# A change to a kernel

A Trainium2 kernel in raw Bass. Each change is traced through the code before it is run; then its result is given, and at the end why.

## The inputs

From the reference program:

~~~python
kernel_name = 'mk_dlrm_tower_d1_rec_r8_1a3c7e'
~~~

The reference program's inputs, by name, type and shape:

~~~text
dense_ctx: float32 [1024, 16]
ids: int32 [1024, 32]
tbl_0: float32 [12500, 64]
tbl_1: float32 [1000, 64]
tbl_2: float32 [1250, 64]
tbl_3: float32 [12500, 64]
tbl_4: float32 [1250, 64]
tbl_5: float32 [1250, 64]
tbl_6: float32 [125000, 64]
tbl_7: float32 [1250, 64]
tbl_8: float32 [1250, 64]
tbl_9: float32 [1250, 64]
tbl_10: float32 [1250, 64]
tbl_11: float32 [1250, 64]
tbl_12: float32 [1250, 64]
tbl_13: float32 [125000, 64]
tbl_14: float32 [12500, 64]
tbl_15: float32 [1250, 64]
tbl_16: float32 [125000, 64]
tbl_17: float32 [1250, 64]
tbl_18: float32 [1250, 64]
tbl_19: float32 [1000, 64]
tbl_20: float32 [12500, 64]
tbl_21: float32 [12500, 64]
tbl_22: float32 [12500, 64]
tbl_23: float32 [1000, 64]
tbl_24: float32 [1250, 64]
tbl_25: float32 [1250, 64]
tbl_26: float32 [12500, 64]
tbl_27: float32 [1000, 64]
tbl_28: float32 [1000, 64]
tbl_29: float32 [1000, 64]
tbl_30: float32 [1250, 64]
tbl_31: float32 [1250, 64]
W_top1: float32 [512, 512]
b_top1: float32 [512]
W_top2: float32 [512, 256]
b_top2: float32 [256]
W_top3: float32 [256, 1]
L0_rec_kernel: float32 [64, 496, 64]
~~~

## The kernel

This version passes the check below.

~~~python
import concourse.bass as bass
from concourse import mybir
from contextlib import ExitStack
BATCH, FIELDS, EMBED, DENSE = 1024, 32, 64, 16
H1, H2 = 512, 256
P = 128
PAIRS = FIELDS * (FIELDS - 1) // 2
HALVES = 2
HB = BATCH // HALVES
BT = HB // P
PACKS = FIELDS // 2
TILE_SUMS = P // 2
ZT = H1 // P
RAW = 8
XRING = 20
TRING = 3
PRING = 10
BURST = 4
KLOADS = ((1, 3), (4, 5), (6, 7), (8, 9), (10, 11), (12, 13), (14, 15))
UNITS = [(k, m) for k in range(1, PACKS) for m in range(k + k % 2)]
NU = len(UNITS)
UNIT_COLS = [EMBED if k == m else P for k, m in UNITS]
UNIT_COL = [sum(UNIT_COLS[:u]) for u in range(NU)]
KCOLS = sum(UNIT_COLS)
SUMS = [(u, n) for u, (k, m) in enumerate(UNITS) for n in range(1 if k == m else 2)]
NS = len(SUMS)
def z_slot(s):
    return s // TILE_SUMS, s % 4, s % TILE_SUMS // 4
BURSTS = [list(range(v, v + BURST)) for v in range(0, HALVES * NU, BURST)]
NB = len(BURSTS)
def packs_due(b):
    if b >= NB:
        return []
    top = [v // NU * PACKS + UNITS[v % NU][0] for v in (BURSTS[b][0] - 1, BURSTS[b][-1]) if v >= 0]
    return list(range(top[0] + 1 if len(top) > 1 else 0, top[-1] + 1))
def phases():
    out, at, flat = [], 0, [(h, s) for h in range(HALVES) for s in range(NS)]
    for b in range(NB + 2):
        ready = min(b, NB) * BURST
        phase = []
        while at < len(flat) and flat[at][0] * NU + SUMS[flat[at][1]][0] < ready:
            phase.append(flat[at])
            at += 1
            if flat[at - 1][1] % TILE_SUMS == TILE_SUMS - 1 or flat[at - 1][1] == NS - 1:
                break
        out.append(phase)
    return out
PHASES = phases()
while not PHASES[-1]:
    PHASES.pop()
PHASES_TO = {(h, s): sum(bool(q) for q in PHASES[:b + 1]) for b, phase in enumerate(PHASES) for h, s in phase}
UNIT_SUMMED = [PHASES_TO[v // NU, max(s for s, (u, _) in enumerate(SUMS) if u == v % NU)] for v in range(HALVES * NU)]
LAST_SUM = [min(NS, (t + 1) * TILE_SUMS) - 1 for t in range(ZT)]
PIECES = 4
MLP_AFTER = {NB // 2 + 2 + piece: piece for piece in range(PIECES)}
PIECE_BANKS = (2, 2, 2, 1)
PER_HALF = sum(PIECE_BANKS)
def piece_count(h, piece):
    return h * PER_HALF + sum(PIECE_BANKS[:piece + 1])
def turns():
    out = []
    for b, burst in enumerate(BURSTS):
        out += [("unit", v) for v in burst]
        if b in MLP_AFTER:
            out.append(("piece", (0, MLP_AFTER[b])))
    return out + [("piece", (1, piece)) for piece in range(PIECES)]
TURNS = turns()
TURN_OF = {who: a for a, who in enumerate(TURNS)}
def build(nc, ids, tables, kmat, dense, w1, b1, w2, b2, w3, sel, sel_dense, ident, y):
    fp32, i32 = mybir.dt.float32, mybir.dt.int32
    ALU, ACT = mybir.AluOpType, mybir.ActivationFunctionType
    ctx = ExitStack()
    with ctx:
        def sb(name, shape, dt=fp32):
            return ctx.enter_context(nc.sbuf_tensor(name, shape, dt))
        def sem(name):
            return ctx.enter_context(nc.semaphore(name))
        ids_sb = sb("ids_sb", [P, BATCH // P, FIELDS], i32)
        ident_sb = sb("ident_sb", [P, P])
        sel_sb = sb("sel_sb", [P, 62])
        sel_dense_sb = sb("sel_dense_sb", [P, 4, 32])
        w1_sb = sb("w1_sb", [P, ZT, H1])
        w2_sb = sb("w2_sb", [P, H1 // P, H2])
        w3_sb = sb("w3_sb", [P, H2 // P])
        b1_sb = sb("b1_sb", [P, H1 // P])
        b2_sb = sb("b2_sb", [P, H2 // P])
        dense_sb = sb("dense_sb", [P, BATCH])
        k_sb = sb("k_sb", [P, KCOLS])
        raw = sb("raw", [P, RAW, BT, 2, EMBED])
        xt = sb("xt", [P, XRING, HB])
        prod = sb("prod", [P, PRING, 2, HB])
        zt = sb("zt", [P, ZT, HB])
        h1 = sb("h1", [P, H1 // P, HB])
        h2 = sb("h2", [P, H2 // P, HB])
        y_sb = sb("y_sb", [1, BATCH])
        t_ps = ctx.enter_context(nc.psum_tensor("t_ps", [P, TRING, 2, HB], fp32))
        prep_ps = ctx.enter_context(nc.psum_tensor("prep_ps", [P, HB], fp32))
        z_ps = ctx.enter_context(nc.psum_tensor("z_ps", [P, HB], fp32))
        ids_in, ident_in, sel_in, weights_in = sem("ids_in"), sem("ident_in"), sem("sel_in"), sem("weights_in")
        k_in = [sem(f"k_in{n}") for n in range(len(KLOADS))]
        gathered = [sem(f"gathered{s}") for s in range(RAW)]
        transposed, x_copied = sem("transposed"), sem("x_copied")
        t_done, prod_done, summed, z_copied = sem("t_done"), sem("prod_done"), sem("summed"), sem("z_copied")
        layer_done, layer_copied, y_stored = sem("layer_done"), sem("layer_copied"), sem("y_stored")
        block = ctx.enter_context(nc.Block())
        def half_unit(v):
            h, u = divmod(v, NU)
            k, m = UNITS[u]
            return h, u, k, m
        @block.sync
        def _(sp):
            sp.dma_start(ids_sb[:], ids).then_inc(ids_in, 16)
            sp.dma_start(ident_sb[:], ident).then_inc(ident_in, 16)
            for n, (first, last) in enumerate(KLOADS):
                us = [u for u, (k, _) in enumerate(UNITS) if first <= k <= last]
                begin, end = UNIT_COL[us[0]], UNIT_COL[us[-1]] + UNIT_COLS[us[-1]]
                sp.dma_start(k_sb[:, begin:end], kmat[:, begin:end]).then_inc(k_in[n], 16)
        @block.gpsimd
        def _(pool):
            pool.wait_ge(ids_in, 16)
            for p in range(HALVES * PACKS):
                h, k = divmod(p, PACKS)
                if p >= RAW:
                    pool.wait_ge(transposed, p - RAW + 1)
                for f in range(2):
                    for t in range(BT):
                        nc.gpsimd.indirect_dma_start(
                            raw[:, p % RAW, t, f, :], None, tables[2 * k + f],
                            bass.IndirectOffsetOnAxis(ap=ids_sb[:, h * BT + t, 2 * k + f:2 * k + f + 1], axis=0),
                        ).then_inc(gathered[p % RAW], 16)
        @block.scalar
        def _(act):
            act.dma_start(sel_sb[:], sel).then_inc(sel_in, 16)
            act.dma_start(sel_dense_sb[:], sel_dense).then_inc(sel_in, 16)
            act.dma_start(dense_sb[:], dense).then_inc(sel_in, 16)
            for dst, src in ((w1_sb, w1), (w2_sb, w2), (w3_sb, w3), (b1_sb, b1), (b2_sb, b2)):
                act.dma_start(dst[:], src).then_inc(weights_in, 16)
            def copy_x(p):
                act.wait_ge(transposed, p + 1)
                if p >= XRING:
                    act.wait_ge(prod_done, NU)
                nc.scalar.activation(xt[:, p % XRING, :], prep_ps[:], ACT.Copy).then_inc(x_copied, 1)
            def copy_z(h, t):
                act.wait_ge(summed, PHASES_TO[h, LAST_SUM[t]])
                if h:
                    act.wait_ge(layer_done, piece_count(0, 1))
                nc.scalar.activation(zt[:, t, :], z_ps[:], ACT.Copy).then_inc(z_copied, 1)
            def copy_layer(h, piece):
                slot = TURN_OF["piece", (h, piece)] % TRING
                if h == 0 and piece == 0:
                    act.wait_ge(weights_in, 80)
                for n in range(PIECE_BANKS[piece]):
                    act.wait_ge(layer_done, piece_count(h, piece) - PIECE_BANKS[piece] + n + 1)
                    if piece < 2:
                        m = 2 * piece + n
                        nc.scalar.activation(h1[:, m, :], t_ps[:, slot, n, :], ACT.Relu,
                                             bias=b1_sb[:, m:m + 1]).then_inc(layer_copied, 1)
                    elif piece == 2:
                        nc.scalar.activation(h2[:, n, :], t_ps[:, slot, n, :], ACT.Relu,
                                             bias=b2_sb[:, n:n + 1]).then_inc(layer_copied, 1)
                    else:
                        nc.scalar.activation(y_sb[:, h * HB:(h + 1) * HB], t_ps[0:1, slot, 0, :],
                                             ACT.Copy).then_inc(layer_copied, 1)
                if piece == PIECES - 1:
                    act.wait_ge(layer_copied, piece_count(h, piece))
                    act.dma_start(y[:, h * HB:(h + 1) * HB], y_sb[:, h * HB:(h + 1) * HB]).then_inc(y_stored, 16)
            for p in packs_due(0):
                copy_x(p)
            for b in range(len(PHASES)):
                if b in MLP_AFTER:
                    copy_layer(0, MLP_AFTER[b])
                for p in packs_due(b + 1):
                    copy_x(p)
                for h, s in PHASES[b]:
                    if s in LAST_SUM:
                        copy_z(h, LAST_SUM.index(s))
            for piece in range(PIECES):
                copy_layer(1, piece)
            act.wait_ge(y_stored, 16 * HALVES)
        @block.vector
        def _(dve):
            def multiply(v):
                h, u, k, m = half_unit(v)
                slot, own = TURN_OF["unit", v] % TRING, v % PRING
                here = (h * PACKS + k) % XRING
                dve.wait_ge(x_copied, h * PACKS + k + 1)
                if v >= PRING:
                    dve.wait_ge(summed, UNIT_SUMMED[v - PRING])
                dve.wait_ge(t_done, v + 1)
                if m < k:
                    nc.vector.tensor_tensor(prod[:, own], t_ps[:, slot],
                                            xt[:, here:here + 1, :].broadcast_to([P, 2, HB]),
                                            ALU.mult).then_inc(prod_done, 1)
                else:
                    before = (h * PACKS + k - 1) % XRING
                    nc.vector.tensor_tensor(prod[EMBED:P, own, 0, :], t_ps[EMBED:P, slot, 0, :],
                                            xt[EMBED:P, before, :], ALU.mult)
                    nc.vector.tensor_tensor(prod[0:EMBED, own, 0, :], t_ps[0:EMBED, slot, 1, :],
                                            xt[0:EMBED, here, :], ALU.mult).then_inc(prod_done, 1)
            for v in range(HALVES * NU):
                multiply(v)
        @block.tensor
        def _(pe):
            def take_turn(a):
                if a >= TRING:
                    kind, who = TURNS[a - TRING]
                    if kind == "unit":
                        pe.wait_ge(prod_done, who + 1)
                    else:
                        pe.wait_ge(layer_copied, piece_count(*who))
                return a % TRING
            def transform(v):
                h, u, k, m = half_unit(v)
                slot = take_turn(TURN_OF["unit", v])
                pe.wait_ge(x_copied, h * PACKS + (k if m == k else m) + 1)
                if h == 0 and any(u == UNITS.index((first, 0)) for first, _ in KLOADS):
                    pe.wait_ge(k_in[[first for first, _ in KLOADS].index(k)], 16)
                cols = slice(UNIT_COL[u], UNIT_COL[u] + UNIT_COLS[u])
                if m < k:
                    x = (h * PACKS + m) % XRING
                    nc.tensor.matmul(t_ps[:, slot, 0, :], k_sb[0:EMBED, cols], xt[0:EMBED, x, :], start=True, stop=True)
                    nc.tensor.matmul(t_ps[:, slot, 1, :], k_sb[EMBED:P, cols], xt[EMBED:P, x, :],
                                     start=True, stop=True).then_inc(t_done, 1)
                else:
                    xa, xb = ((h * PACKS + kk) % XRING for kk in (k - 1, k))
                    nc.tensor.matmul(t_ps[EMBED:P, slot, 0, :], k_sb[0:EMBED, cols], xt[0:EMBED, xa, :],
                                     start=True, stop=True)
                    nc.tensor.matmul(t_ps[0:EMBED, slot, 1, :], k_sb[EMBED:P, cols], xt[EMBED:P, xb, :],
                                     start=True, stop=True).then_inc(t_done, 1)
            def transpose_pack(p):
                pe.wait_ge(gathered[p % RAW], 128 * (p // RAW + 1))
                if p:
                    pe.wait_ge(x_copied, p)
                for t in range(BT):
                    last = nc.tensor.transpose(prep_ps[:, t * P:(t + 1) * P], raw[:, p % RAW, t, :, :], ident_sb[:])
                last.then_inc(transposed, 1)
            def feature_sums(phase):
                h, s = phase[-1]
                pe.wait_ge(prod_done, h * NU + SUMS[s][0] + 1)
                for h, s in phase:
                    u, n = SUMS[s]
                    tile, group, pos = z_slot(s)
                    if s % TILE_SUMS == 0 and h * ZT + tile:
                        pe.wait_ge(z_copied, h * ZT + tile)
                    last_tile = tile == ZT - 1
                    last = nc.tensor.matmul(z_ps[32 * group:32 * group + 32, :], sel_sb[:, 30 - 2 * pos:62 - 2 * pos],
                                            prod[:, (h * NU + u) % PRING, n, :], start=(pos == 0),
                                            stop=(pos == 15 and not last_tile))
                if s == NS - 1:
                    for group in range(4):
                        last = nc.tensor.matmul(z_ps[32 * group:32 * group + 32, :], sel_dense_sb[:, group, :],
                                                dense_sb[:, h * HB:(h + 1) * HB], start=False, stop=True)
                last.then_inc(summed, 1)
            def layer(h, piece):
                slot = take_turn(TURN_OF["piece", (h, piece)])
                if piece == 0:
                    pe.wait_ge(z_copied, (h + 1) * ZT)
                    if h == 0:
                        pe.wait_ge(weights_in, 80)
                if piece < 2:
                    for n in range(2):
                        m = 2 * piece + n
                        for t in range(ZT):
                            last = nc.tensor.matmul(t_ps[:, slot, n, :], w1_sb[:, t, m * P:(m + 1) * P], zt[:, t, :],
                                                    start=(t == 0), stop=(t == ZT - 1))
                        last.then_inc(layer_done, 1)
                elif piece == 2:
                    for n in range(2):
                        for t in range(H1 // P):
                            if n == 0:
                                pe.wait_ge(layer_copied, h * PER_HALF + t + 1)
                            last = nc.tensor.matmul(t_ps[:, slot, n, :], w2_sb[:, t, n * P:(n + 1) * P], h1[:, t, :],
                                                    start=(t == 0), stop=(t == H1 // P - 1))
                        last.then_inc(layer_done, 1)
                else:
                    for t in range(H2 // P):
                        pe.wait_ge(layer_copied, h * PER_HALF + H1 // P + t + 1)
                        last = nc.tensor.matmul(t_ps[0:1, slot, 0, :], w3_sb[:, t:t + 1], h2[:, t, :],
                                                start=(t == 0), stop=(t == H2 // P - 1))
                    last.then_inc(layer_done, 1)
            pe.wait_ge(ident_in, 16)
            for p in packs_due(0):
                transpose_pack(p)
            pe.wait_ge(sel_in, 48)
            for b in range(len(PHASES)):
                if b < NB:
                    for v in BURSTS[b]:
                        transform(v)
                if b in MLP_AFTER:
                    layer(0, MLP_AFTER[b])
                for p in packs_due(b + 1):
                    transpose_pack(p)
                if PHASES[b]:
                    feature_sums(PHASES[b])
            for piece in range(PIECES):
                layer(1, piece)
def kernel(dense_ctx, ids, W_top1, b_top1, W_top2, b_top2, W_top3, L0_rec_kernel, **tables):
    import numpy as np
    import concourse.bacc as bacc
    from concourse.bass_utils import run_bass_kernel_spmd
    def pair(i, j):
        return i * (2 * FIELDS - 1 - i) // 2 + (j - i - 1)
    k_epf = np.ascontiguousarray(np.asarray(L0_rec_kernel).transpose(2, 1, 0))
    w1 = np.asarray(W_top1)
    kmat = np.zeros((P, KCOLS), k_epf.dtype)
    w1_rows = np.zeros((ZT, P, H1), w1.dtype)
    sel = np.zeros((P, 62), np.float32)
    sel[:EMBED, 30] = 1
    sel[EMBED:, 31] = 1
    sel_dense = np.zeros((P, 4, 32), np.float32)
    for u, (k, m) in enumerate(UNITS):
        col = UNIT_COL[u]
        if m < k:
            for a in range(2):
                for c in range(2):
                    kmat[a * EMBED:(a + 1) * EMBED, col + c * EMBED:col + (c + 1) * EMBED] = \
                        k_epf[:, pair(2 * m + a, 2 * k + c)]
        else:
            kmat[:EMBED, col:col + EMBED] = k_epf[:, pair(2 * k - 2, 2 * k - 1)]
            kmat[EMBED:, col:col + EMBED] = k_epf[:, pair(2 * k, 2 * k + 1)].T
    for s, (u, n) in enumerate(SUMS):
        k, m = UNITS[u]
        tile, group, pos = z_slot(s)
        row = 32 * group + 2 * pos
        for c in range(2):
            p = pair(2 * m + n, 2 * k + c) if m < k else (pair(2 * k, 2 * k + 1), pair(2 * k - 2, 2 * k - 1))[c]
            w1_rows[tile, row + c] = w1[p]
    for d in range(DENSE):
        group, r = divmod(d, 4)
        sel_dense[d, group, 28 + r] = 1
        w1_rows[ZT - 1, 32 * group + 28 + r] = w1[PAIRS + d]
    dense = np.zeros((P, BATCH), np.asarray(dense_ctx).dtype)
    dense[:DENSE] = np.asarray(dense_ctx).T
    def tiles(a):
        a = np.asarray(a)
        return np.ascontiguousarray(a.reshape(-1, P, a.shape[1]).transpose(1, 0, 2))
    arrays = {
        "ids": np.ascontiguousarray(np.asarray(ids).reshape(BATCH // P, P, FIELDS).transpose(1, 0, 2)),
        "kmat": kmat,
        "dense": dense,
        "w1": np.ascontiguousarray(w1_rows.transpose(1, 0, 2)),
        "b1": np.ascontiguousarray(np.asarray(b_top1).reshape(-1, P).T),
        "w2": tiles(W_top2),
        "b2": np.ascontiguousarray(np.asarray(b_top2).reshape(-1, P).T),
        "w3": np.ascontiguousarray(np.asarray(W_top3).reshape(-1, P).T),
        "sel": sel,
        "sel_dense": sel_dense,
        "ident": np.eye(P, dtype=np.float32),
    }
    for f in range(FIELDS):
        arrays[f"tbl_{f}"] = np.ascontiguousarray(tables[f"tbl_{f}"])
    nc = bacc.Bacc("TRN2", target_bir_lowering=False, num_devices=1)
    aps = {n: nc.dram_tensor(n, a.shape, mybir.dt.from_np(a.dtype), kind="ExternalInput").ap()
           for n, a in arrays.items()}
    y = nc.dram_tensor("y", (1, BATCH), mybir.dt.float32, kind="ExternalOutput").ap()
    build(nc, tables=[aps.pop(f"tbl_{f}") for f in range(FIELDS)], y=y, **aps)
    r = run_bass_kernel_spmd(nc, [arrays], core_ids=[0])
    return r.results[0]["y"].reshape(BATCH, 1)
~~~

## The check

Each version is built for the chip and then run in the instruction-level simulator with its race detector on. The run must end, and the outputs must be finite and agree with the reference within bounds. A version can fail by a data race, a semaphore race, a deadlock, NaN or inf, wrong values, a read of memory that it has not written, or a refusal by the build. The simulator fills memory that was never written with NaN and refuses most reads of bytes that still belong to an earlier tile. The race detector takes semaphore waits and drains, with what follows from them, as order. Queue order serves between TensorE's matmuls and transposes, except in the row-tile case below; on another engine it does not order a compute instruction's write after an earlier compute instruction's read, whatever the distance. It also counts as data races, when nothing orders them, two engines on one PSUM bank and 32-partition quadrant, reads included; two matmuls from different row tiles of one tiling mode into one bank and quadrant; and two Pool instructions in which different Q7 cores both read or both write the same 16 partitions, the cores being counted from each operand's start partition. A wait on an engine's compute instruction covers its earlier compute instructions. Most reads of SBUF or PSUM bytes last written under another tensor's name are refused, padding included.

## Change 1, to the kernel above

~~~diff
--- before.py
+++ after.py
@@ -5,65 +5,61 @@
 H1, H2 = 512, 256
 P = 128
 PAIRS = FIELDS * (FIELDS - 1) // 2
-HALVES = 2
-HB = BATCH // HALVES
-BT = HB // P
+QUARTERS = 4
+QB = BATCH // QUARTERS
+BT = QB // P
 PACKS = FIELDS // 2
-TILE_SUMS = P // 2
-ZT = H1 // P
-RAW = 8
-XRING = 20
+W = 2 * QB
+ZT = 2
+RAW = 16
+XRING = 2 * PACKS
 TRING = 3
-PRING = 10
+PRING = 8
 BURST = 4
-KLOADS = ((1, 3), (4, 5), (6, 7), (8, 9), (10, 11), (12, 13), (14, 15))
-UNITS = [(k, m) for k in range(1, PACKS) for m in range(k + k % 2)]
+UNITS = [(k, tuple(range(m, min(m + 2, k)))) for k in range(1, PACKS) for m in range(0, k, 2)]
 NU = len(UNITS)
-UNIT_COLS = [EMBED if k == m else P for k, m in UNITS]
-UNIT_COL = [sum(UNIT_COLS[:u]) for u in range(NU)]
-KCOLS = sum(UNIT_COLS)
-SUMS = [(u, n) for u, (k, m) in enumerate(UNITS) for n in range(1 if k == m else 2)]
-NS = len(SUMS)
-def z_slot(s):
-    return s // TILE_SUMS, s % 4, s % TILE_SUMS // 4
-BURSTS = [list(range(v, v + BURST)) for v in range(0, HALVES * NU, BURST)]
-NB = len(BURSTS)
+NB = NU // BURST
+TILE_BURSTS = NB // ZT
+PACK_COL = [P * (k * (k - 1) // 2) + EMBED * (k // 2) for k in range(PACKS + 1)]
+KCOLS = PACK_COL[PACKS]
+def weight_cols(k, m):
+    begin = PACK_COL[k] + P * m
+    return slice(begin, begin + (EMBED if m == k else P))
+def burst_sums(b):
+    sums = [(u, n) for u in range(b * BURST, (b + 1) * BURST) for n in range(2)]
+    return sorted(sums, key=lambda un: un[1] == 1 and len(UNITS[un[0]][1]) == 1)
+Z_SLOT = {un: (b // TILE_BURSTS, at % 4, 2 * (b % TILE_BURSTS) + at // 4)
+          for b in range(NB) for at, un in enumerate(burst_sums(b))}
+FREE = [Z_SLOT[u, 1] for u, (_, ms) in enumerate(UNITS) if len(ms) == 1]
+FREE_GROUPS = sorted({(t, g) for t, g, _ in FREE})
 def packs_due(b):
-    if b >= NB:
+    q, at = divmod(b, NB)
+    if q >= QUARTERS:
         return []
-    top = [v // NU * PACKS + UNITS[v % NU][0] for v in (BURSTS[b][0] - 1, BURSTS[b][-1]) if v >= 0]
-    return list(range(top[0] + 1 if len(top) > 1 else 0, top[-1] + 1))
-def phases():
-    out, at, flat = [], 0, [(h, s) for h in range(HALVES) for s in range(NS)]
-    for b in range(NB + 2):
-        ready = min(b, NB) * BURST
-        phase = []
-        while at < len(flat) and flat[at][0] * NU + SUMS[flat[at][1]][0] < ready:
-            phase.append(flat[at])
-            at += 1
-            if flat[at - 1][1] % TILE_SUMS == TILE_SUMS - 1 or flat[at - 1][1] == NS - 1:
-                break
-        out.append(phase)
-    return out
-PHASES = phases()
-while not PHASES[-1]:
-    PHASES.pop()
-PHASES_TO = {(h, s): sum(bool(q) for q in PHASES[:b + 1]) for b, phase in enumerate(PHASES) for h, s in phase}
-UNIT_SUMMED = [PHASES_TO[v // NU, max(s for s, (u, _) in enumerate(SUMS) if u == v % NU)] for v in range(HALVES * NU)]
-LAST_SUM = [min(NS, (t + 1) * TILE_SUMS) - 1 for t in range(ZT)]
+    last = UNITS[at * BURST + BURST - 1][0]
+    due = [k for k in range(PACKS) if k <= last and (at == 0 or k > UNITS[at * BURST - 1][0])]
+    if at == 0 and q:
+        due = due[2:]
+    due = [q * PACKS + k for k in due]
+    if at == NB - 1 and q < QUARTERS - 1:
+        due += [(q + 1) * PACKS, (q + 1) * PACKS + 1]
+    return due
 PIECES = 4
-MLP_AFTER = {NB // 2 + 2 + piece: piece for piece in range(PIECES)}
+PIECE_BURST = 2
 PIECE_BANKS = (2, 2, 2, 1)
-PER_HALF = sum(PIECE_BANKS)
-def piece_count(h, piece):
-    return h * PER_HALF + sum(PIECE_BANKS[:piece + 1])
+PER_QUARTER = sum(PIECE_BANKS)
+def piece_after(b):
+    q, at = divmod(b, NB)
+    return (q - 1, at - PIECE_BURST) if q and 0 <= at - PIECE_BURST < PIECES else None
+def piece_count(q, piece):
+    return q * PER_QUARTER + sum(PIECE_BANKS[:piece + 1])
 def turns():
     out = []
-    for b, burst in enumerate(BURSTS):
-        out += [("unit", v) for v in burst]
-        if b in MLP_AFTER:
-            out.append(("piece", (0, MLP_AFTER[b])))
-    return out + [("piece", (1, piece)) for piece in range(PIECES)]
+    for b in range(QUARTERS * NB):
+        out += [("unit", b * BURST + n) for n in range(BURST)]
+        if piece_after(b):
+            out.append(("piece", piece_after(b)))
+    return out + [("piece", (QUARTERS - 1, piece)) for piece in range(PIECES)]
 TURNS = turns()
 TURN_OF = {who: a for a, who in enumerate(TURNS)}
 def build(nc, ids, tables, kmat, dense, w1, b1, w2, b2, w3, sel, sel_dense, ident, y):
@@ -78,8 +74,8 @@
         ids_sb = sb("ids_sb", [P, BATCH // P, FIELDS], i32)
         ident_sb = sb("ident_sb", [P, P])
         sel_sb = sb("sel_sb", [P, 62])
-        sel_dense_sb = sb("sel_dense_sb", [P, 4, 32])
-        w1_sb = sb("w1_sb", [P, ZT, H1])
+        sel_dense_sb = sb("sel_dense_sb", [P, len(FREE_GROUPS), 32])
+        w1_sb = sb("w1_sb", [P, 2 * ZT, H1])
         w2_sb = sb("w2_sb", [P, H1 // P, H2])
         w3_sb = sb("w3_sb", [P, H2 // P])
         b1_sb = sb("b1_sb", [P, H1 // P])
@@ -87,117 +83,123 @@
         dense_sb = sb("dense_sb", [P, BATCH])
         k_sb = sb("k_sb", [P, KCOLS])
         raw = sb("raw", [P, RAW, BT, 2, EMBED])
-        xt = sb("xt", [P, XRING, HB])
-        prod = sb("prod", [P, PRING, 2, HB])
-        zt = sb("zt", [P, ZT, HB])
-        h1 = sb("h1", [P, H1 // P, HB])
-        h2 = sb("h2", [P, H2 // P, HB])
+        xt = sb("xt", [P, XRING, QB])
+        prod = sb("prod", [P, PRING, 4, QB])
+        zt = sb("zt", [P, ZT, W])
+        h1 = sb("h1", [P, H1 // P, QB])
+        h2 = sb("h2", [P, H2 // P, QB])
         y_sb = sb("y_sb", [1, BATCH])
-        t_ps = ctx.enter_context(nc.psum_tensor("t_ps", [P, TRING, 2, HB], fp32))
-        prep_ps = ctx.enter_context(nc.psum_tensor("prep_ps", [P, HB], fp32))
-        z_ps = ctx.enter_context(nc.psum_tensor("z_ps", [P, HB], fp32))
+        t_ps = ctx.enter_context(nc.psum_tensor("t_ps", [P, TRING, 4, QB], fp32))
+        prep_ps = ctx.enter_context(nc.psum_tensor("prep_ps", [P, 2, QB], fp32))
+        z_ps = ctx.enter_context(nc.psum_tensor("z_ps", [P, W], fp32))
         ids_in, ident_in, sel_in, weights_in = sem("ids_in"), sem("ident_in"), sem("sel_in"), sem("weights_in")
-        k_in = [sem(f"k_in{n}") for n in range(len(KLOADS))]
+        k_in = [sem(f"k_in{k}") for k in range(PACKS)]
         gathered = [sem(f"gathered{s}") for s in range(RAW)]
         transposed, x_copied = sem("transposed"), sem("x_copied")
         t_done, prod_done, summed, z_copied = sem("t_done"), sem("prod_done"), sem("summed"), sem("z_copied")
         layer_done, layer_copied, y_stored = sem("layer_done"), sem("layer_copied"), sem("y_stored")
         block = ctx.enter_context(nc.Block())
-        def half_unit(v):
-            h, u = divmod(v, NU)
-            k, m = UNITS[u]
-            return h, u, k, m
         @block.sync
         def _(sp):
             sp.dma_start(ids_sb[:], ids).then_inc(ids_in, 16)
-            sp.dma_start(ident_sb[:], ident).then_inc(ident_in, 16)
-            for n, (first, last) in enumerate(KLOADS):
-                us = [u for u, (k, _) in enumerate(UNITS) if first <= k <= last]
-                begin, end = UNIT_COL[us[0]], UNIT_COL[us[-1]] + UNIT_COLS[us[-1]]
-                sp.dma_start(k_sb[:, begin:end], kmat[:, begin:end]).then_inc(k_in[n], 16)
+            sp.dma_start(sel_sb[:], sel).then_inc(sel_in, 16)
+            sp.dma_start(sel_dense_sb[:], sel_dense).then_inc(sel_in, 16)
+            for k in range(1, PACKS):
+                if k >= 4:
+                    sp.wait_ge(transposed, k - 3)
+                cols = slice(PACK_COL[k], PACK_COL[k + 1])
+                sp.dma_start(k_sb[:, cols], kmat[:, cols]).then_inc(k_in[k], 16)
         @block.gpsimd
         def _(pool):
             pool.wait_ge(ids_in, 16)
-            for p in range(HALVES * PACKS):
-                h, k = divmod(p, PACKS)
+            for p in range(QUARTERS * PACKS):
+                q, k = divmod(p, PACKS)
                 if p >= RAW:
                     pool.wait_ge(transposed, p - RAW + 1)
                 for f in range(2):
                     for t in range(BT):
                         nc.gpsimd.indirect_dma_start(
                             raw[:, p % RAW, t, f, :], None, tables[2 * k + f],
-                            bass.IndirectOffsetOnAxis(ap=ids_sb[:, h * BT + t, 2 * k + f:2 * k + f + 1], axis=0),
+                            bass.IndirectOffsetOnAxis(ap=ids_sb[:, q * BT + t, 2 * k + f:2 * k + f + 1], axis=0),
                         ).then_inc(gathered[p % RAW], 16)
         @block.scalar
         def _(act):
-            act.dma_start(sel_sb[:], sel).then_inc(sel_in, 16)
-            act.dma_start(sel_dense_sb[:], sel_dense).then_inc(sel_in, 16)
+            act.dma_start(ident_sb[:], ident).then_inc(ident_in, 16)
             act.dma_start(dense_sb[:], dense).then_inc(sel_in, 16)
-            for dst, src in ((w1_sb, w1), (w2_sb, w2), (w3_sb, w3), (b1_sb, b1), (b2_sb, b2)):
-                act.dma_start(dst[:], src).then_inc(weights_in, 16)
+            def load_weights():
+                for dst, src in ((w1_sb, w1), (w2_sb, w2), (w3_sb, w3), (b1_sb, b1), (b2_sb, b2)):
+                    act.dma_start(dst[:], src).then_inc(weights_in, 16)
             def copy_x(p):
                 act.wait_ge(transposed, p + 1)
                 if p >= XRING:
-                    act.wait_ge(prod_done, NU)
-                nc.scalar.activation(xt[:, p % XRING, :], prep_ps[:], ACT.Copy).then_inc(x_copied, 1)
-            def copy_z(h, t):
-                act.wait_ge(summed, PHASES_TO[h, LAST_SUM[t]])
-                if h:
-                    act.wait_ge(layer_done, piece_count(0, 1))
+                    act.wait_ge(prod_done, (p // PACKS - 1) * NU)
+                nc.scalar.activation(xt[:, p % XRING, :], prep_ps[:, p % 2, :], ACT.Copy).then_inc(x_copied, 1)
+            def copy_z(q, t):
+                act.wait_ge(summed, q * NB + (t + 1) * TILE_BURSTS)
+                if q:
+                    act.wait_ge(layer_done, piece_count(q - 1, 1))
                 nc.scalar.activation(zt[:, t, :], z_ps[:], ACT.Copy).then_inc(z_copied, 1)
-            def copy_layer(h, piece):
-                slot = TURN_OF["piece", (h, piece)] % TRING
-                if h == 0 and piece == 0:
+            def copy_layer(q, piece):
+                slot = TURN_OF["piece", (q, piece)] % TRING
+                if q == 0 and piece == 0:
                     act.wait_ge(weights_in, 80)
                 for n in range(PIECE_BANKS[piece]):
-                    act.wait_ge(layer_done, piece_count(h, piece) - PIECE_BANKS[piece] + n + 1)
+                    act.wait_ge(layer_done, piece_count(q, piece) - PIECE_BANKS[piece] + n + 1)
                     if piece < 2:
                         m = 2 * piece + n
-                        nc.scalar.activation(h1[:, m, :], t_ps[:, slot, n, :], ACT.Relu,
+                        nc.scalar.activation(h1[:, m, :], t_ps[:, slot, 2 * n, :], ACT.Relu,
                                              bias=b1_sb[:, m:m + 1]).then_inc(layer_copied, 1)
                     elif piece == 2:
-                        nc.scalar.activation(h2[:, n, :], t_ps[:, slot, n, :], ACT.Relu,
+                        nc.scalar.activation(h2[:, n, :], t_ps[:, slot, 2 * n, :], ACT.Relu,
                                              bias=b2_sb[:, n:n + 1]).then_inc(layer_copied, 1)
                     else:
-                        nc.scalar.activation(y_sb[:, h * HB:(h + 1) * HB], t_ps[0:1, slot, 0, :],
+                        nc.scalar.activation(y_sb[:, q * QB:(q + 1) * QB], t_ps[0:1, slot, 0, :],
                                              ACT.Copy).then_inc(layer_copied, 1)
                 if piece == PIECES - 1:
-                    act.wait_ge(layer_copied, piece_count(h, piece))
-                    act.dma_start(y[:, h * HB:(h + 1) * HB], y_sb[:, h * HB:(h + 1) * HB]).then_inc(y_stored, 16)
+                    act.wait_ge(layer_copied, piece_count(q, piece))
+                    act.dma_start(y[:, q * QB:(q + 1) * QB], y_sb[:, q * QB:(q + 1) * QB]).then_inc(y_stored, 16)
             for p in packs_due(0):
                 copy_x(p)
-            for b in range(len(PHASES)):
-                if b in MLP_AFTER:
-                    copy_layer(0, MLP_AFTER[b])
-                for p in packs_due(b + 1):
-                    copy_x(p)
-                for h, s in PHASES[b]:
-                    if s in LAST_SUM:
-                        copy_z(h, LAST_SUM.index(s))
+            for b in range(QUARTERS * NB + 1):
+                if piece_after(b):
+                    copy_layer(*piece_after(b))
+                if b >= NB:
+                    for p in packs_due(b + 1):
+                        copy_x(p)
+                if b and b % TILE_BURSTS == 0:
+                    copy_z(*divmod(b // TILE_BURSTS - 1, ZT))
+                if b < NB:
+                    for p in packs_due(b + 1):
+                        copy_x(p)
+                if b == TILE_BURSTS:
+                    load_weights()
             for piece in range(PIECES):
-                copy_layer(1, piece)
-            act.wait_ge(y_stored, 16 * HALVES)
+                copy_layer(QUARTERS - 1, piece)
+            act.wait_ge(y_stored, 16 * QUARTERS)
         @block.vector
         def _(dve):
             def multiply(v):
-                h, u, k, m = half_unit(v)
+                q, u = divmod(v, NU)
+                k, ms = UNITS[u]
                 slot, own = TURN_OF["unit", v] % TRING, v % PRING
-                here = (h * PACKS + k) % XRING
-                dve.wait_ge(x_copied, h * PACKS + k + 1)
-                if v >= PRING:
-                    dve.wait_ge(summed, UNIT_SUMMED[v - PRING])
+                here, before = (q * PACKS + k) % XRING, (q * PACKS + k - 1) % XRING
+                if ms[0] == 0:
+                    dve.wait_ge(x_copied, q * PACKS + k + 1)
+                if v >= PRING and v % BURST == 0:
+                    dve.wait_ge(summed, v // BURST - 1)
                 dve.wait_ge(t_done, v + 1)
-                if m < k:
+                if len(ms) == 2:
                     nc.vector.tensor_tensor(prod[:, own], t_ps[:, slot],
-                                            xt[:, here:here + 1, :].broadcast_to([P, 2, HB]),
+                                            xt[:, here:here + 1, :].broadcast_to([P, 4, QB]),
                                             ALU.mult).then_inc(prod_done, 1)
                 else:
-                    before = (h * PACKS + k - 1) % XRING
-                    nc.vector.tensor_tensor(prod[EMBED:P, own, 0, :], t_ps[EMBED:P, slot, 0, :],
+                    nc.vector.tensor_tensor(prod[:, own, 0:4:2, :], t_ps[:, slot, 0:4:2, :],
+                                            xt[:, here:here + 1, :].broadcast_to([P, 2, QB]), ALU.mult)
+                    nc.vector.tensor_tensor(prod[EMBED:P, own, 1, :], t_ps[EMBED:P, slot, 1, :],
                                             xt[EMBED:P, before, :], ALU.mult)
-                    nc.vector.tensor_tensor(prod[0:EMBED, own, 0, :], t_ps[0:EMBED, slot, 1, :],
+                    nc.vector.tensor_tensor(prod[0:EMBED, own, 1, :], t_ps[0:EMBED, slot, 3, :],
                                             xt[0:EMBED, here, :], ALU.mult).then_inc(prod_done, 1)
-            for v in range(HALVES * NU):
+            for v in range(QUARTERS * NU):
                 multiply(v)
         @block.tensor
         def _(pe):
@@ -210,71 +212,79 @@
                         pe.wait_ge(layer_copied, piece_count(*who))
                 return a % TRING
             def transform(v):
-                h, u, k, m = half_unit(v)
+                q, u = divmod(v, NU)
+                k, ms = UNITS[u]
                 slot = take_turn(TURN_OF["unit", v])
-                pe.wait_ge(x_copied, h * PACKS + (k if m == k else m) + 1)
-                if h == 0 and any(u == UNITS.index((first, 0)) for first, _ in KLOADS):
-                    pe.wait_ge(k_in[[first for first, _ in KLOADS].index(k)], 16)
-                cols = slice(UNIT_COL[u], UNIT_COL[u] + UNIT_COLS[u])
-                if m < k:
-                    x = (h * PACKS + m) % XRING
-                    nc.tensor.matmul(t_ps[:, slot, 0, :], k_sb[0:EMBED, cols], xt[0:EMBED, x, :], start=True, stop=True)
-                    nc.tensor.matmul(t_ps[:, slot, 1, :], k_sb[EMBED:P, cols], xt[EMBED:P, x, :],
-                                     start=True, stop=True).then_inc(t_done, 1)
-                else:
-                    xa, xb = ((h * PACKS + kk) % XRING for kk in (k - 1, k))
-                    nc.tensor.matmul(t_ps[EMBED:P, slot, 0, :], k_sb[0:EMBED, cols], xt[0:EMBED, xa, :],
+                if ms[-1] >= k - 2:
+                    pe.wait_ge(x_copied, q * PACKS + (ms[-1] if len(ms) == 2 else k) + 1)
+                if q == 0 and ms[0] == 0:
+                    pe.wait_ge(k_in[k], 16)
+                for i, m in enumerate(ms):
+                    cols, x = weight_cols(k, m), (q * PACKS + m) % XRING
+                    nc.tensor.matmul(t_ps[:, slot, i, :], k_sb[0:EMBED, cols], xt[0:EMBED, x, :], start=True, stop=True)
+                    last = nc.tensor.matmul(t_ps[:, slot, 2 + i, :], k_sb[EMBED:P, cols], xt[EMBED:P, x, :],
+                                            start=True, stop=True)
+                if len(ms) == 1:
+                    cols = weight_cols(k, k)
+                    xa, xb = ((q * PACKS + kk) % XRING for kk in (k - 1, k))
+                    nc.tensor.matmul(t_ps[EMBED:P, slot, 1, :], k_sb[0:EMBED, cols], xt[0:EMBED, xa, :],
                                      start=True, stop=True)
-                    nc.tensor.matmul(t_ps[0:EMBED, slot, 1, :], k_sb[EMBED:P, cols], xt[EMBED:P, xb, :],
-                                     start=True, stop=True).then_inc(t_done, 1)
+                    last = nc.tensor.matmul(t_ps[0:EMBED, slot, 3, :], k_sb[EMBED:P, cols], xt[EMBED:P, xb, :],
+                                            start=True, stop=True)
+                last.then_inc(t_done, 1)
             def transpose_pack(p):
-                pe.wait_ge(gathered[p % RAW], 128 * (p // RAW + 1))
-                if p:
-                    pe.wait_ge(x_copied, p)
+                pe.wait_ge(gathered[p % RAW], 32 * BT * (p // RAW + 1))
+                if p >= 2:
+                    pe.wait_ge(x_copied, p - 1)
                 for t in range(BT):
-                    last = nc.tensor.transpose(prep_ps[:, t * P:(t + 1) * P], raw[:, p % RAW, t, :, :], ident_sb[:])
+                    last = nc.tensor.transpose(prep_ps[:, p % 2, t * P:(t + 1) * P], raw[:, p % RAW, t, :, :], ident_sb[:])
                 last.then_inc(transposed, 1)
-            def feature_sums(phase):
-                h, s = phase[-1]
-                pe.wait_ge(prod_done, h * NU + SUMS[s][0] + 1)
-                for h, s in phase:
-                    u, n = SUMS[s]
-                    tile, group, pos = z_slot(s)
-                    if s % TILE_SUMS == 0 and h * ZT + tile:
-                        pe.wait_ge(z_copied, h * ZT + tile)
-                    last_tile = tile == ZT - 1
-                    last = nc.tensor.matmul(z_ps[32 * group:32 * group + 32, :], sel_sb[:, 30 - 2 * pos:62 - 2 * pos],
-                                            prod[:, (h * NU + u) % PRING, n, :], start=(pos == 0),
-                                            stop=(pos == 15 and not last_tile))
-                if s == NS - 1:
-                    for group in range(4):
-                        last = nc.tensor.matmul(z_ps[32 * group:32 * group + 32, :], sel_dense_sb[:, group, :],
-                                                dense_sb[:, h * HB:(h + 1) * HB], start=False, stop=True)
+            def feature_sums(b):
+                q, at = divmod(b, NB)
+                pe.wait_ge(prod_done, (b + 1) * BURST)
+                if at % TILE_BURSTS == 0 and b:
+                    pe.wait_ge(z_copied, b // TILE_BURSTS)
+                for u, n in burst_sums(at):
+                    tile, group, pos = Z_SLOT[u, n]
+                    rows, weights = slice(32 * group, 32 * group + 32), sel_sb[:, 30 - 2 * pos:62 - 2 * pos]
+                    own = (q * NU + u) % PRING
+                    if n == 0 or len(UNITS[u][1]) == 2:
+                        last = nc.tensor.matmul(z_ps[rows, :], weights, prod[:, own, 2 * n:2 * n + 2, :],
+                                                start=(pos == 0), stop=(pos == 15 and (tile, group) not in FREE_GROUPS))
+                    else:
+                        last = nc.tensor.matmul(z_ps[rows, 0:QB], weights, prod[:, own, 2, :], start=False,
+                                                stop=(pos == 15))
+                if at % TILE_BURSTS == TILE_BURSTS - 1:
+                    for n, (tile, group) in enumerate(FREE_GROUPS):
+                        if tile == at // TILE_BURSTS:
+                            last = nc.tensor.matmul(z_ps[32 * group:32 * group + 32, QB:W], sel_dense_sb[:, n, :],
+                                                    dense_sb[:, q * QB:(q + 1) * QB], start=False, stop=True)
                 last.then_inc(summed, 1)
-            def layer(h, piece):
-                slot = take_turn(TURN_OF["piece", (h, piece)])
+            def layer(q, piece):
+                slot = take_turn(TURN_OF["piece", (q, piece)])
                 if piece == 0:
-                    pe.wait_ge(z_copied, (h + 1) * ZT)
-                    if h == 0:
+                    pe.wait_ge(z_copied, (q + 1) * ZT)
+                    if q == 0:
                         pe.wait_ge(weights_in, 80)
                 if piece < 2:
                     for n in range(2):
                         m = 2 * piece + n
-                        for t in range(ZT):
-                            last = nc.tensor.matmul(t_ps[:, slot, n, :], w1_sb[:, t, m * P:(m + 1) * P], zt[:, t, :],
-                                                    start=(t == 0), stop=(t == ZT - 1))
+                        for t in range(2 * ZT):
+                            last = nc.tensor.matmul(t_ps[:, slot, 2 * n, :], w1_sb[:, t, m * P:(m + 1) * P],
+                                                    zt[:, t // 2, t % 2 * QB:(t % 2 + 1) * QB],
+                                                    start=(t == 0), stop=(t == 2 * ZT - 1))
                         last.then_inc(layer_done, 1)
                 elif piece == 2:
                     for n in range(2):
                         for t in range(H1 // P):
                             if n == 0:
-                                pe.wait_ge(layer_copied, h * PER_HALF + t + 1)
-                            last = nc.tensor.matmul(t_ps[:, slot, n, :], w2_sb[:, t, n * P:(n + 1) * P], h1[:, t, :],
+                                pe.wait_ge(layer_copied, q * PER_QUARTER + t + 1)
+                            last = nc.tensor.matmul(t_ps[:, slot, 2 * n, :], w2_sb[:, t, n * P:(n + 1) * P], h1[:, t, :],
                                                     start=(t == 0), stop=(t == H1 // P - 1))
                         last.then_inc(layer_done, 1)
                 else:
                     for t in range(H2 // P):
-                        pe.wait_ge(layer_copied, h * PER_HALF + H1 // P + t + 1)
+                        pe.wait_ge(layer_copied, q * PER_QUARTER + H1 // P + t + 1)
                         last = nc.tensor.matmul(t_ps[0:1, slot, 0, :], w3_sb[:, t:t + 1], h2[:, t, :],
                                                 start=(t == 0), stop=(t == H2 // P - 1))
                     last.then_inc(layer_done, 1)
@@ -282,18 +292,22 @@
             for p in packs_due(0):
                 transpose_pack(p)
             pe.wait_ge(sel_in, 48)
-            for b in range(len(PHASES)):
+            for b in range(QUARTERS * NB + 1):
+                if b < QUARTERS * NB:
+                    for v in range(b * BURST, (b + 1) * BURST):
+                        transform(v)
+                if piece_after(b):
+                    layer(*piece_after(b))
+                if b >= NB:
+                    for p in packs_due(b + 1):
+                        transpose_pack(p)
+                if b:
+                    feature_sums(b - 1)
                 if b < NB:
-                    for v in BURSTS[b]:
-                        transform(v)
-                if b in MLP_AFTER:
-                    layer(0, MLP_AFTER[b])
-                for p in packs_due(b + 1):
-                    transpose_pack(p)
-                if PHASES[b]:
-                    feature_sums(PHASES[b])
+                    for p in packs_due(b + 1):
+                        transpose_pack(p)
             for piece in range(PIECES):
-                layer(1, piece)
+                layer(QUARTERS - 1, piece)
 def kernel(dense_ctx, ids, W_top1, b_top1, W_top2, b_top2, W_top3, L0_rec_kernel, **tables):
     import numpy as np
     import concourse.bacc as bacc
@@ -303,32 +317,32 @@
     k_epf = np.ascontiguousarray(np.asarray(L0_rec_kernel).transpose(2, 1, 0))
     w1 = np.asarray(W_top1)
     kmat = np.zeros((P, KCOLS), k_epf.dtype)
-    w1_rows = np.zeros((ZT, P, H1), w1.dtype)
+    w1_rows = np.zeros((2 * ZT, P, H1), w1.dtype)
     sel = np.zeros((P, 62), np.float32)
     sel[:EMBED, 30] = 1
     sel[EMBED:, 31] = 1
-    sel_dense = np.zeros((P, 4, 32), np.float32)
-    for u, (k, m) in enumerate(UNITS):
-        col = UNIT_COL[u]
-        if m < k:
-            for a in range(2):
+    sel_dense = np.zeros((P, len(FREE_GROUPS), 32), np.float32)
+    for u, (k, ms) in enumerate(UNITS):
+        for n in range(2):
+            tile, group, pos = Z_SLOT[u, n]
+            row = 32 * group + 2 * pos
+            for i, m in enumerate(ms):
+                begin = weight_cols(k, m).start
                 for c in range(2):
-                    kmat[a * EMBED:(a + 1) * EMBED, col + c * EMBED:col + (c + 1) * EMBED] = \
-                        k_epf[:, pair(2 * m + a, 2 * k + c)]
-        else:
-            kmat[:EMBED, col:col + EMBED] = k_epf[:, pair(2 * k - 2, 2 * k - 1)]
-            kmat[EMBED:, col:col + EMBED] = k_epf[:, pair(2 * k, 2 * k + 1)].T
-    for s, (u, n) in enumerate(SUMS):
-        k, m = UNITS[u]
-        tile, group, pos = z_slot(s)
-        row = 32 * group + 2 * pos
-        for c in range(2):
-            p = pair(2 * m + n, 2 * k + c) if m < k else (pair(2 * k, 2 * k + 1), pair(2 * k - 2, 2 * k - 1))[c]
-            w1_rows[tile, row + c] = w1[p]
+                    p = pair(2 * m + n, 2 * k + c)
+                    kmat[n * EMBED:(n + 1) * EMBED, begin + c * EMBED:begin + (c + 1) * EMBED] = k_epf[:, p]
+                    w1_rows[2 * tile + i, row + c] = w1[p]
+            if len(ms) == 1 and n == 0:
+                cols = weight_cols(k, k)
+                above, within = pair(2 * k - 2, 2 * k - 1), pair(2 * k, 2 * k + 1)
+                kmat[:EMBED, cols] = k_epf[:, above]
+                kmat[EMBED:, cols] = k_epf[:, within].T
+                w1_rows[2 * tile + 1, row] = w1[within]
+                w1_rows[2 * tile + 1, row + 1] = w1[above]
     for d in range(DENSE):
-        group, r = divmod(d, 4)
-        sel_dense[d, group, 28 + r] = 1
-        w1_rows[ZT - 1, 32 * group + 28 + r] = w1[PAIRS + d]
+        tile, group, pos = FREE[d // 2]
+        sel_dense[d, FREE_GROUPS.index((tile, group)), 2 * pos + d % 2] = 1
+        w1_rows[2 * tile + 1, 32 * group + 2 * pos + d % 2] = w1[PAIRS + d]
     dense = np.zeros((P, BATCH), np.asarray(dense_ctx).dtype)
     dense[:DENSE] = np.asarray(dense_ctx).T
     def tiles(a):
~~~

### Trace

1. Hunks in order.
- Constants: halves become quarters, QB = 256, BT = 2, RAW = 16, XRING = 32, PRING = 8. Units hold up to two m values; `Z_SLOT`, `FREE` and `PACK_COL` are new.
- Schedule: `packs_due`, `piece_after` and `turns` run over 64 bursts.
- Buffers: xt, prod, zt, h1 and h2 are reshaped. t_ps is [P, 3, 4, 256], prep_ps is [P, 2, 256], z_ps is [P, 512]. There is one k_in per pack.
- SP: ids, sel, sel_dense, then K loads behind `transposed`.
- Pool: 64 packs, four gathers each.
- ACT: ident, dense, late weights, `copy_x` from `prep_ps[:, p % 2, :]`, and new copy_z and copy_layer counts.
- DVE: one 4-wide product, or three for a single unit; the `summed` wait comes once a burst.
- PE: four matmuls a unit, `transpose_pack` into halves of prep_ps behind `x_copied >= p - 1`, new sums, dense rows and layers.
- Host: kmat, w1_rows and sel_dense are repacked.

2. Counts. Units per k are 1,1,2,2,3,3,4,4,5,5,6,6,7,7,8, so NU = 64, NB = 16 and TILE_BURSTS = 8. Each burst has 8 sums: group is `at % 4`, pos is `2 * (b % 8) + at // 4`, from 0 to 15. Single units are u = 0, 3, 8, 15, 24, 35, 48, 63. Their n = 1 sums sort last, at 6 or 7, so pos is odd and at least 1. A `start=False` matmul on `0:QB` therefore always follows a full-width `start=(pos == 0)` one. FREE has 8 entries, two dense features each: 16 = DENSE. FREE_GROUPS is (0,2), (0,3), (1,3), which matches sel_dense's middle dimension of 3. Closed.

3. K columns. `PACK_COL[k+1] - PACK_COL[k]` is 128k, plus 64 when k is odd. Pack 15 begins at 13440 + 448 = 13888 and ends at 13888 + 1920 + 64 = 15872 = 15360 + 512 = KCOLS. `weight_cols(15, 15)` is 15808 to 15872. Closed by `slice(begin, begin + (EMBED if m == k else P))`.

4. SBUF bytes per partition. k_sb 63488, raw 16384, xt 32768, prod 32768, w1 8192, w2, zt, h1, dense and y 4096 each, h2 2048, and under 3 KiB for the rest. The sum is about 179000, below 208 KiB. PSUM: t_ps 12288, prep_ps 2048 and z_ps 2048 give exactly 16384, all eight banks.

5. Start of the DMAs. sel_in gets 32 from SP and 16 from ACT, and PE waits for the total, 48. SP's first wait is `transposed >= 1`, before k = 4. Packs 0 to 3 are transposed in `packs_due(0)` and need only ident and the gathers. No cycle there. gathered[p % 16] gets 4 * 16 = 64 per use, equal to `32 * BT`; reuse in Pool follows `transposed >= p - 15`.

6. t_ps. Index 0 and 1 of a slot share one bank (2 * 256 * 4 = 2048 bytes), index 2 and 3 the other. Do different row tiles meet in one bank? `k_sb[0:EMBED, cols]` feeds index i, and `k_sb[EMBED:P, cols]` feeds 2 + i. For a single unit, rows 0 to 63 write index 1 and rows 64 to 127 write index 3. Each bank gets one row tile per turn. A turn three later waits on prod_done or layer_copied. Layers use index `2 * n`, so ACT reads bank n = 0 while PE writes the other. Closed.

7. prod ring. Burst b reuses the slots of burst b - 2. DVE waits `summed >= b - 1`, the count after feature_sums(b - 2), which PE issues in its iteration b - 1, before transforms of b. Neither a race nor a cycle. The three DVE products of a single unit write disjoint regions, and the increment on the last covers the earlier ones.

8. prep_ps. Could PE write it while ACT reads it? The tensor is [P, 2, 256] fp32: half 0 is bytes 0 to 1023, half 1 is bytes 1024 to 2047. After t_ps's 12288 bytes it occupies one bank, number 6. The old wait was

`if p: pe.wait_ge(x_copied, p)`

so a transpose followed every earlier copy. The new one is

`if p >= 2: pe.wait_ge(x_copied, p - 1)`

First trips: `packs_due(0)` has last = UNITS[3][0] = 3, hence packs 0, 1, 2, 3. PE transposes pack 0 into half 0 and raises transposed to 1. ACT's `copy_x(0)` waits `transposed >= 1` and reads `prep_ps[:, 0, :]` on all 128 partitions. PE goes on to pack 1, which waits only `gathered[1] >= 64`, and transposes into `prep_ps[:, 1, ...]`. The bytes differ, the bank and all four quadrants are the same.

9. Does anything else order copy 0 against transpose 1? gathered[1] is raised by Pool gathers whose only predecessor is ids_in, since p = 1 is below RAW. SP's waits on transposed do not reach PE here. copy_x(0) waits for transposed >= 1 only, so transpose 1 is not ordered before it either. Pack 2 waits `x_copied >= 1`: copy 0 is done, but copy 1 is unordered against transpose 2. Pack 3 waits 2, leaving copy 2 free. Later trips inside any `packs_due` list with two packs, such as packs 16 and 17 at b = 15, have the same gap.

10. Is it a fault when the halves are disjoint? The Trainium skill's page on PSUM, the Partial Sum Buffer, says a TensorE write against a ScalarE access in one bank and quadrant raises a collision even at disjoint columns, and tells authors to guard by bank and quadrant, not by address. The check counts the pair as a data race too. The fault depends on order alone, so slow gathers that happen to separate the accesses in time do not supply it.

11. Remaining places. xt reuse: p = 32 waits `prod_done >= 64`, so all of quarter 0's products are done, and through t_done its transforms. z_ps: `z_copied >= b // 8` at each tile start keeps PE off while ACT reads. zt: copy_z of quarter q waits for layer_done through piece 1 of q - 1. Groups (0,2) and (0,3) close with `stop=True` only on columns `QB:W`; the skill describes last_mm as having no observable effect on hardware. w1 rows: pair m = ms[i] goes to chunk `2 * tile + i`, matching `zt[:, t // 2, t % 2 * QB:...]`. The arithmetic holds.

12. Weighing. The waits do not close at prep_ps. The earliest fault is transpose 1 against copy_x(0) in bank 6, unordered on every schedule and repeated for later packs. The forecast is a data race by PSUM bank conflict.

Verdict before the run: it fails with a data race (chance of passing: 4 in 100).

### Result

The version failed with a data race.

~~~text
PsumBankConflict: PSUM bank conflict (core 0): PE WRITE(prep_ps) and the earlier Activation READ(prep_ps) both use PSUM bank 6, partitions 0-31, and nothing orders them: the earlier instruction is Activation instruction #3 and engine PE is only synchronized with Activation instructions through #0.
Prior Instruction I-906 : ACT Activation wait:S[transposed]>=1 out=[dt.float32@xt_set:[[8192, 128], [1, 256]]] in=[dt.float32@prep_ps_set:[[512, 128], [1, 256]], 0, 1, 0] func=ActivationFunctionType.Copy  update:S[x_copied]++1
Current Instruction I-1865 :  PE Matmult wait:S[gathered1]>=64 out=[dt.float32@prep_ps_set+256:[[512, 128], [1, 128]]] in=[dt.float32@ident_sb_set:[[128, 128], [1, 128]], dt.float32@raw_set+256:[[4096, 128], [1, 128]]] start_tensor_calc=True stop_tensor_calc=True is_transpose=True tile_size=(128, 128) tile_position=(0, 0) 
~~~

## Why change 1 failed

Another version passed the same check. Against the failing version (the hunks that bear on the fault; 4 others are left out):

~~~diff
--- before.py
+++ after.py
@@ -90,7 +94,7 @@
         h2 = sb("h2", [P, H2 // P, QB])
         y_sb = sb("y_sb", [1, BATCH])
         t_ps = ctx.enter_context(nc.psum_tensor("t_ps", [P, TRING, 4, QB], fp32))
-        prep_ps = ctx.enter_context(nc.psum_tensor("prep_ps", [P, 2, QB], fp32))
+        prep_ps = ctx.enter_context(nc.psum_tensor("prep_ps", [P, QB], fp32))
         z_ps = ctx.enter_context(nc.psum_tensor("z_ps", [P, W], fp32))
         ids_in, ident_in, sel_in, weights_in = sem("ids_in"), sem("ident_in"), sem("sel_in"), sem("weights_in")
         k_in = [sem(f"k_in{k}") for k in range(PACKS)]
@@ -133,7 +137,7 @@
                 act.wait_ge(transposed, p + 1)
                 if p >= XRING:
                     act.wait_ge(prod_done, (p // PACKS - 1) * NU)
-                nc.scalar.activation(xt[:, p % XRING, :], prep_ps[:, p % 2, :], ACT.Copy).then_inc(x_copied, 1)
+                nc.scalar.activation(xt[:, p % XRING, :], prep_ps[:], ACT.Copy).then_inc(x_copied, 1)
             def copy_z(q, t):
                 act.wait_ge(summed, q * NB + (t + 1) * TILE_BURSTS)
                 if q:
@@ -234,10 +236,10 @@
                 last.then_inc(t_done, 1)
             def transpose_pack(p):
                 pe.wait_ge(gathered[p % RAW], 32 * BT * (p // RAW + 1))
-                if p >= 2:
-                    pe.wait_ge(x_copied, p - 1)
+                if p:
+                    pe.wait_ge(x_copied, p)
                 for t in range(BT):
-                    last = nc.tensor.transpose(prep_ps[:, p % 2, t * P:(t + 1) * P], raw[:, p % RAW, t, :, :], ident_sb[:])
+                    last = nc.tensor.transpose(prep_ps[:, t * P:(t + 1) * P], raw[:, p % RAW, t, :, :], ident_sb[:])
                 last.then_inc(transposed, 1)
             def feature_sums(b):
                 q, at = divmod(b, NB)
~~~

The message reports an unordered pair in one PSUM bank: PE's transpose of pack 1 (I-1865, waiting only `gathered1>=64`) and ACT's `copy_x(0)` (I-906, waiting `transposed>=1`). `prep_ps` is [P, 2, QB] fp32, 2 × 1024 bytes. Behind t_ps's 12288 bytes both halves lie in bank 6. The wait `if p >= 2: pe.wait_ge(x_copied, p - 1)` protects only the same half, two packs back. Pack 1 has no ACT wait at all, so nothing orders it against the read of half 0.

The deciding rule is ordering by bank and quadrant, not by bytes. It stands in the check, in the message and on the Trainium skill's PSUM page.

In the repair, `if p: pe.wait_ge(x_copied, p)` holds each transpose until every earlier copy is done, while `act.wait_ge(transposed, p + 1)` orders the copy after its own transpose. That is the cure. With it the second half has no use, so `prep_ps` becomes [P, QB] and the `p % 2` index goes.

A chip is exposed to harm as well: where the two accesses overlap, the page gives a `PSUM_COLLISION` error and mostly wrong data in the reader, disjoint columns included. Whether they overlap in a given execution was not run.

The trace in hindsight. The forecast was right. Step 8, with steps 9 and 10, decided it: two halves, one bank, no wait for pack 1. The message confirms bank 6, the ACT read and the PE write.
One statement of step 5 is false. Step 5 says packs 0 to 3 "need only ident and the gathers"; pack 2 also waits `x_copied >= 1` and pack 3 `x_copied >= 2`, as step 9 has it. Its no-cycle finding survives, since those copies wait only on `transposed`.
The recounts hold: 64 units, 15872 columns, about 179000 SBUF bytes (178328), 16384 PSUM bytes. The printed hunks of the passing version show the xt wait of step 11 unchanged; four hunks are not printed, so they do not show whether the packing and the prod ring of steps 2, 3 and 7 stay as they were.

To carry over. When a PSUM buffer is split in two so that TensorE can write one half while ScalarE reads the other, compute the byte size of a half: if both fit in one 2 KiB bank and share quadrants, each write still needs a wait on the latest read, not the one before it.
